# A change to a kernel

A Trainium2 kernel in raw Bass. Each change is traced through the code before it is run; then its result is given, and at the end why.

## The inputs

The reference program's inputs, by name, type and shape:

~~~text
x: float32 [16, 256, 256]
ctx_1024: float32 [16, 256, 256]
L0_xattn_gamma_media: float32 [256]
L0_xattn_beta_media: float32 [256]
L0_xattn_gamma_lat: float32 [256]
L0_xattn_beta_lat: float32 [256]
L0_xattn_Wq: float32 [256, 1024]
L0_xattn_bq: float32 [1024]
L0_xattn_Wkv: float32 [256, 2048]
L0_xattn_bkv: float32 [2048]
L0_xattn_Wo: float32 [1024, 256]
L0_xattn_bo: float32 [256]
L0_ffn_W1: float32 [1024, 256]
L0_ffn_b1: float32 [1024]
L0_ffn_W2: float32 [256, 1024]
L0_ffn_b2: float32 [256]
L0_ffn_scale: float32 []
L1_xattn_Wq_w: float32 [256, 256]
L1_xattn_Wq_b: float32 [256]
L1_xattn_Wk_w: float32 [256, 256]
L1_xattn_Wk_b: float32 [256]
L1_xattn_Wv_w: float32 [256, 256]
L1_xattn_Wv_b: float32 [256]
L1_ffn_Wg: float32 [8, 256, 256]
L1_ffn_Wu: float32 [8, 256, 256]
L1_ffn_Wd: float32 [8, 256, 256]
L1_ffn_Wr: float32 [256, 8]
L1_ffn_temperature: float32 [1]
~~~

## The kernel

This version passes the check below. Parts that the changes do not touch are left out, as marked.

~~~python
import concourse.bass as bass
from concourse import mybir
from contextlib import ExitStack
from dataclasses import dataclass
from typing import Any, Callable
F32 = mybir.dt.float32
F32R = mybir.dt.float32r
ACT = mybir.ActivationFunctionType
ALU = mybir.AluOpType
AX = mybir.AxisListType
P = 128
B = 16
S = 256
D = 256
# ... lines 15 to 17 left out
def f32(ap):
    return ap.bitcast(F32)
class Region:
    def __init__(self, nc, start, size):
        self.nc, self.start, self.top, self.end = nc, start, start, start + size
    def over(self):
        return Region(self.nc, self.start, self.end - self.start)
    def put(self, name, shape, dt=F32, raw=False, odd=None):
        size = 4
        for n in shape[1:]:
            size *= n
        if odd is not None:
            self.top = (self.top - 64 * odd + 127) // 128 * 128 + 64 * odd
        assert self.top + size <= self.end, (name, self.top + size - self.end)
        t = self.nc.alloc_sbuf_tensor_at(name, shape, dt, offset=self.top)
        r = self.nc.alloc_sbuf_tensor_at(name + "_raw", shape, F32, offset=self.top) if raw else None
        self.top += (size + 31) // 32 * 32
# ... lines 35 to 44 stand in the diff
            start += size
@dataclass
class Beside:
    early: Callable
# ... lines 49 to 63 left out
class Order:
    def __init__(self, names, first, before=None, step=0, turn=None):
        self.names, self.first, self.before = names, first, before
        self.step, self.turn = step, turn
# ... lines 68 to 71 left out
    def done(self, name, i):
        if name in self.names[:i]:
            return self.at(len(self.names[:i]) - 1 - self.names[:i][::-1].index(name)) + 1
        back = self.before.index_from_end(name)
        return self.at(-back) + 1
    def index_from_end(self, name):
        return self.names[::-1].index(name) + 1
def latent_attention(nc, ctx, mem, x, ctx_in, x1, g_media, b_media, g_lat, b_lat, Wq, bq, Wkv, bkv, Wo, bo):
    H = 8
    DH = Wq.shape[1] // H
    INNER = H * DH
    KT = 2 * ST
    SK = KT * P
    QSCALE = float(DH) ** -0.5
    RING = 4
    HALF = INNER // 2
    def slot(h, prev, nxt):
# ... lines 89 to 99 left out
        return out + [("T", h, 0), ("T", h, 1)]
    def last_slot(h):
# ... lines 102 to 110 left out
        return out + [("T", h, 0), ("T", h, 1)]
# ... lines 112 to 123 left out
    last = Order(turn_fills(True, False) + [("O", H - 1)], tail_first, Order(loop_names, 0))
    def sem(name):
        return ctx.enter_context(nc.semaphore("a_" + name))
    of = mem.of
    low = of["small"]
# ... lines 129 to 163 left out
    PARTS = ("V0", "K0", "Q0", "V1", "K1", "Q1", "O0", "O1")
    w_in = {part: sem(f"w_in_{part}") for part in PARTS}
    affine_in, c_small, bo_in = sem("affine_in"), sem("c_small"), sem("bo_in")
    consts = sem("consts")
    w_hi, w_lo, bq_ready = sem("w_hi"), sem("w_lo"), sem("bq_ready")
    ring_full, ring_hi, ring_lo = sem("ring_full"), sem("ring_hi"), sem("ring_lo")
    in_x, in_c, in_res = sem("in_x"), sem("in_c"), sem("in_res")
    dve_step, pool_step, took = sem("dve_step"), sem("pool_step"), sem("took")
    var_ready, rstd_ready = sem("var_ready"), sem("rstd_ready")
    ln_ready, lnT_ready, aff_ready, kv_ready = sem("ln_ready"), sem("lnT_ready"), sem("aff_ready"), sem("kv_ready")
    kv_hi = sem("kv_hi")
    sim_full, max_ready, exp_done, inv_ready, prob_ready = (
        sem(n) for n in ("sim_full", "max_ready", "exp_done", "inv_ready", "prob_ready"))
    wo_full, res_ready, x1_ready, x1_out = sem("wo_full"), sem("res_ready"), sem("x1_ready"), sem("x1_out")
# ... lines 178 to 197 left out
    def sync(sp, other):
        def load(part):
# ... lines 200 to 205 left out
            sp.dma_start(weight_part(part)[0], w).then_inc(w_in[part], 16)
# ... lines 207 to 240 left out
    def gpsimd(pool, other):
        def take(s, value):
            pool.wait_ge(s, value)
            pool.sem_inc(took, 1)
# ... lines 245 to 247 left out
        nc.gpsimd.affine_select(out=ident[:], in_=ident[:], compare_op=ALU.not_equal, fill=1.0, base=0,
                                pattern=[[-1, P]], channel_multiplier=1).then_inc(consts, 1)
# ... lines 250 to 260 left out
        def bias_residual(b, prev):
# ... lines 262 to 264 left out
            nc.gpsimd.tensor_tensor(x_res[:], x_res[:], bo_b[:].unsqueeze(1).to_broadcast([P, ST, D]),
                                    ALU.add).then_inc(res_ready, 1)
# ... lines 267 to 289 left out
    def scalar(act, other):
# ... lines 291 to 297 left out
        def weights_high(part):
            act.wait_ge(w_in[part], 16)
            raw, high, _ = weight_part(part)
            nc.scalar.activation(high, raw, ACT.Copy, scale=QSCALE if part[0] == "Q" else 1.0).then_inc(w_hi, 1)
# ... lines 302 to 308 left out
        nc.scalar.activation(bq_s[:], bq_raw[:], ACT.Copy, scale=QSCALE).then_inc(bq_ready, 1)
        act.wait_ge(bq_ready, 1)
        def high_half(order, i):
# ... lines 312 to 323 left out
            elif name[0] == "V":
                nc.scalar.activation(vh[h // KT][:, h % KT, :], bank[:], ACT.Copy).then_inc(ring_hi, 1)
            elif name[0] == "T":
                nc.scalar.activation(pth[:, :, name[2] * P:(name[2] + 1) * P],
                                     bank[:].rearrange("p (k q) -> p k q", k=KT), ACT.Copy).then_inc(ring_hi, 1)
# ... lines 329 to 372 left out
    def vector(dve, other):
        def take(s, value):
            dve.wait_ge(s, value)
            dve.sem_inc(took, 1)
        def norm_stats(b, k):
            src = (c_in, x_in, x_ln)[k]
# ... lines 379 to 389 left out
        def norm_apply(b, k):
            src, dst = ((c_in, c_ln), (x_in, x_ln), (x_ln, x_ln2))[k]
# ... lines 392 to 421 left out
        def low_half(order, i):
# ... lines 423 to 426 left out
            if name[0] == "K":
                nc.vector.scalar_tensor_tensor(ktl[:, h % 2], bank[:], bkv_s[:, 0, h:h + 1], f32(kth[:, h % 2]),
                                               ALU.add, ALU.subtract).then_inc(ring_lo, 1)
# ... lines 430 to 438 left out
            elif name[0] == "T":
                cols = slice(name[2] * P, (name[2] + 1) * P)
                nc.vector.tensor_tensor(ptl[:, :, cols], bank[:].rearrange("p (k q) -> p k q", k=KT),
                                        f32(pth[:, :, cols]), ALU.subtract).then_inc(ring_lo, 1)
            else:
                nc.vector.scalar_tensor_tensor(otl[:, h], bank[:, 0:S], bkv_s[:, 1, h:h + 1], f32(oth[:, h]),
                                               ALU.add, ALU.subtract).then_inc(ring_lo, 1)
# ... lines 446 to 457 left out
        def residual(b):
# ... lines 459 to 461 left out
            nc.vector.tensor_tensor(x_out[:].rearrange("p t d -> p (t d)"), ps_x[:],
                                    x_res[:].rearrange("p t d -> p (t d)"), ALU.add).then_inc(x1_ready, 1)
# ... lines 464 to 517 left out
    def tensor(pe, other):
# ... lines 519 to 542 left out
        def fill(order, i, b):
# ... lines 544 to 548 left out
            if name[0] == "K":
                cols = slice(h * DH, (h + 1) * DH)
                last = product(bank[:], range(DC), lambda c: wkh[:, c, cols], lambda c: wkl[:, c, cols],
                               lambda c: kvh[:, c, :], lambda c: kvl[:, c, :])
            elif name[0] == "Q":
                for j in range(2):
                    cols = slice((2 * h + j) * DH, (2 * h + j + 1) * DH)
                    last = product(bank[:, j * S:(j + 1) * S], range(DC), lambda c: wqh[:, c, cols],
                                   lambda c: wql[:, c, cols], lambda c: kvh[:, c, S:], lambda c: kvl[:, c, S:])
            elif name[0] == "V":
                rows = slice(h % KT * P, (h % KT + 1) * P)
                cols = slice(h // KT * HALF, (h // KT + 1) * HALF)
                last = product(bank[:], range(DC), lambda c: kvh[:, c, rows], lambda c: kvl[:, c, rows],
                               lambda c: wvh[:, c, cols], lambda c: wvl[:, c, cols])
            elif name[0] == "T":
# ... lines 564 to 568 left out
            else:
                pe.wait_ge(ring_lo, order.done(("T", h, ST - 1), i))
                cols = slice(h % KT * DH, (h % KT + 1) * DH)
                last = product(bank[:, 0:S], range(KT), lambda k: vh[h // KT][:, k, cols],
                               lambda k: vl[h // KT][:, k, cols], lambda k: pth[:, k, :], lambda k: ptl[:, k, :])
            last.then_inc(ring_full, 1)
        def project_out(b, order, i, t):
            if t == 0:
                pe.wait_ge(ring_lo, order.done(("O", H - 1), i))
            q = slice(t * P, (t + 1) * P)
# ... lines 579 to 582 left out
        pe.wait_ge(consts, 1)
# ... lines 584 to 625 left out
    def fill_count(h, name):
        at = sum(len(last_slot(k)) for k in range(h))
        return last.at(at + last.names[at:].index(name)) + 1
    names = ("consts", "kv_ready", "x1_ready", "x1_out", "ring_full", "ring_lo", "sim_full", "exp_done", "wo_full", "took")
    sems = dict(zip(names, (consts, kv_ready, x1_ready, x1_out, ring_full, ring_lo, sim_full, exp_done, wo_full, took)))
    return FirstHalf(sync, gpsimd, scalar, vector, tensor, ident, mhalf, (ring, sim, ps_c, ps_x), sems, fill_count)
# ... lines 632 to 638 stand in the diff
    A4 = D // NL
    GOLDEN_CENTER = 1.0 / 2.718281828459045
    GOLDEN_LOWER = 0.5 - 0.2876820724517809
    GOLDEN_UPPER = 0.5
    QSCALE = float(D) ** -0.5
    BANK = {("H", 0): 0, ("H", 1): 1, ("H", 2): 2, ("H", 3): 3, "Y0": 0, "Y1": 1, "V": 2, "B": 0,
            "Q": 1, "S": 3, "T": 0, "A": 2, "O": 1, "C": 3, "R": 0}
    def sem(name):
        return ctx.enter_context(nc.semaphore("b_" + name))
    of = {name: region if name == "low" else region.over() for name, region in mem.of.items()}
    def put(region, name, shape, dt=F32, raw=False, odd=None):
        return of[region].put("b_" + name, shape, dt, raw, odd)
    w1h, (w1_raw, w1l) = put("low", "w1h", [P, DC, HID], F32R, odd=1), put(
        "low", "w1l", [P, DC, HID], F32R, raw=True, odd=1)
# ... lines 653 to 659 stand in the diff
    row_eps, row_rstd = put("low", "row_eps", [ROWS, 1]), put("low", "row_rstd", [ROWS, 1])
    b2_b, bv_b = put("low", "b2_b", [P, D]), put("low", "bv_b", [P, D])
    b1_s = put("low", "b1_s", [P, HC])
    bqk_raw, bqk = put("low", "bqk_raw", [P, 2, DC]), put("low", "bqk", [P, 2, DC, 2], F32R)
# ... lines 664 to 667 left out
    index = put("low", "index", [P, E])
# ... lines 669 to 672 left out
    x1_s, ln = put("inputs", "x1_s", [P, ST, D]), put("inputs", "ln", [P, ST, D])
    xth, xtl = (put("inputs", n, [P, DC, S], F32R, odd=0) for n in ("xth", "xtl"))
    gel = [put("inputs", "gel", [P, ST * S])[:]]
    pr = put("inputs", "pr", [P, ST, S])
    gel.append(pr[:].rearrange("p t s -> p (t s)"))
    x2_s = put("inputs", "x2_s", [P, ST, D])
    HROW = S + 16
    hh, hl = (put("w_values", n, [P, HC, HROW], F32R, odd=0) for n in ("hh", "hl"))
    Q, V, PT = (slice(n, n + 3, 2) for n in (1, 4, 5))
    mh, (wk_raw, ml) = put("w_queries", "mh", [P, DC, D], F32R, odd=1), put("w_queries", "ml", [P, DC, D], F32R, raw=True,
                                                                        odd=1)
    wvh, (wv_raw, wvl) = put("w_queries", "wvh", [P, DC, D], F32R, odd=1), put(
        "w_queries", "wvl", [P, DC, D], F32R, raw=True, odd=1)
    cth, (wq_raw, ctl) = put("w_queries", "cth", [P, DC, S], F32R, odd=0), put(
        "w_queries", "ctl", [P, DC, S], F32R, raw=True, odd=0)
    once = {"K": (wk_raw, mh, ml), "Q": (wq_raw, cth, ctl), "V": (wv_raw, wvh, wvl)}
    v_b, rt = put("w_queries", "v_b", [P, D]), put("w_queries", "rt", [P, S])
    wr = put("w_queries", "wr", [P, DC, P], F32R)
# ... lines 691 to 704 left out
        raw, low = put(HOME[e], f"wel{e}", [P, 3, DC, D], F32R, raw=True, odd=1)
# ... lines 706 to 711 left out
    OWN = {("H", 0): ps_c, ("H", 1): ps_x, ("H", 2): ps_c, ("H", 3): ps_x, "Y0": ps_c, "Y1": ps_x, "A": ps_c,
           "M": ps_c, "UV": ps_x, "B": ps_x, "V": ps_c, "Q": ps_x, "S": ps_c, "T": ps_x, "O": ps_x}
    def bank(n, name):
        return OWN[name] if isinstance(n, int) and n == 0 and name in OWN else ring[BANK[name]]
    small_in = sem("small_in")
    w1_in, w2_in, wqkv_in = sem("w1_in"), sem("w2_in"), sem("wqkv_in")
    expert_in = [sem(f"expert_in{e}") for e in range(E)]
    warm_hi, warm_lo = sem("warm_hi"), sem("warm_lo")
# ... lines 720 to 727 stand in the diff
    consts = sem("consts")
    def of_each(what, names):
        return {n: sem(f"{what}_{n if isinstance(n, str) else n[0] + str(n[1])}") for n in names}
    full = of_each("full", [n for n in BANK if n not in ("Y0", "Y1")])
    hi = of_each("hi", [n for n in BANK if n not in ("Y0", "Y1", "O")])
    lo = of_each("lo", [n for n in BANK if n not in ("Y0", "Y1")])
    x1_in, x1_biased, x2_ready, x2_biased = (sem(n) for n in ("x1_in", "x1_biased", "x2_ready", "x2_biased"))
    y_full = sem("y_full")
    ct_in, ct_hi, ct_lo = sem("ct_in"), sem("ct_hi"), sem("ct_lo")
    stats_ready, var_ready, rstd_ready, ln_ready, veps_ready = (
        {w: sem(f"{n}_{w}") for w in "ABC"}
        for n in ("stats_ready", "var_ready", "rstd_ready", "ln_ready", "veps_ready"))
    gel_ready, max_ready = sem("gel_ready"), sem("max_ready")
    gate_full, up_full, silu_done, he_ready, he_hi, he_lo, down_full, acc_ready = (
        sem(n) for n in ("gate_full", "up_full", "silu_done", "he_ready", "he_hi", "he_lo", "down_full", "acc_ready"))
    sig_ready, dist_ready, exps_ready, wts_ready = (
        sem(n) for n in ("sig_ready", "dist_ready", "exps_ready", "wts_ready"))
    route_step = sem("route_step")
    took = first.sems["took"]
    out_done = sem("out_done")
# ... lines 748 to 756 left out
    def w2_rows(tile):
        return tile[:, 0:W2ROW * HC].rearrange("p (c z) -> p c z", z=W2ROW)[:, :, 0:D]
    def w_piece(w, q, tile):
# ... lines 760 to 762 left out
        return w2_rows(tile).rearrange("p (m two) d -> p two m d", two=2)[:, a, :, b * 2 * A4:(b + 1) * 2 * A4]
    W = {"1": (w1_raw, w1h, w1l), "2": (w2_raw, w2h, w2l)}
    def rank_one(w, q, k):
        a, b = divmod(q, 2)
# ... lines 767 to 773 stand in the diff
    WARM_AT = {2: 0, 3: 1, 4: 2, 5: 2, 6: 3, 7: 4}
    def warm_in(slot):
        return [e for e, s in WARM_AT.items() if s == slot]
    x1_t = x1.rearrange("b (t p) d -> b p t d", p=P)
    out_t = out.rearrange("b (t p) d -> b p t d", p=P)
    x1_r = x1.rearrange("b (g r) d -> b g r d", r=ROWS)[:, 0]
    z_t, z_two = z, z.rearrange("b (r two) d -> b two r d", two=2)
    ct_t = ctxT.rearrange("b (c p) s -> b p c s", p=P)
    def sync(sp):
        def take(s, value):
            sp.wait_ge(s, value)
            sp.sem_inc(took, 1)
        def rows_load(n):
# ... lines 787 to 794 stand in the diff
            for c in range(DC):
                sp.dma_start(odd_raw[:, c, :], z_two[n, 1][:, c * P:(c + 1) * P].rearrange("r p -> p r"),
                             allow_slow_non_contiguous=True).then_inc(spread_in, 16)
# ... lines 798 to 800 left out
        def early(h):
            for dst, src in ((b1_s[:], b1), (bqk_raw[:, 0, :], bq), (bqk_raw[:, 1, :], bk)):
                sp.dma_start(dst, src).then_inc(small_in, 16)
            for dst, src in ((b2_b, b2), (bv_b, bv)):
                sp.dma_start(dst[:], src.to_broadcast([P, D])).then_inc(small_in, 16)
            sp.dma_start(lscale[:], scale.to_broadcast([P, 1])).then_inc(small_in, 16)
# ... lines 807 to 813 left out
        def beside(h, done):
# ... lines 815 to 819 left out
            if done == "input":
                take(lo["H", 2], 1)
# ... lines 822 to 825 left out
                take(x2_ready, 1)
# ... lines 827 to 832 left out
                sp.wait_ge(first.sems["ring_full"], first.fill_count(7, ("T", 7, 1)))
# ... lines 834 to 841 left out
        def rest():
            sp.sem_inc(out_done, 16)
            def turn(t, chain, more, more2, warm):
                if more2:
                    rows_load(t + 2)
                if more:
                    take(ct_lo, t + 1)
                    sp.dma_start(ct_raw[:], ct_t[t + 1]).then_inc(ct_in, 16)
                    take(x2_ready, t + 1)
                    sp.dma_start(x1_s[:], x1_t[t + 1]).then_inc(x1_in, 16)
                if more2:
                    rows_spread(t + 2)
                take(acc_ready, t * E + 2)
# ... lines 855 to 858 left out
    def gpsimd(pool):
        def take(s, value):
            pool.wait_ge(s, value)
            pool.sem_inc(took, 1)
        def rstd_of(n, w):
            take(var_ready[w], n + 1)
            nc.gpsimd.tensor_scalar(veps[:], mv[:, :, 1], EPS, 1.0, ALU.add, ALU.mult).then_inc(veps_ready[w], 1)
            pool.wait_ge(veps_ready[w], n + 1)
            nc.gpsimd.tensor_tensor(rstd[:], veps[:], mhalf[:], ALU.pow).then_inc(rstd_ready[w], 1)
        def bias_x1(n):
            pool.wait_ge(ln_ready["A"], n + 1)
            nc.gpsimd.tensor_tensor(x1_s[:], x1_s[:], b2_b[:].unsqueeze(1).to_broadcast([P, ST, D]), ALU.add)\
                .then_inc(x1_biased, 1)
        def bias_x2(n):
            pool.wait_ge(ln_ready["B"], n + 1)
            nc.gpsimd.tensor_tensor(x2_s[:], x2_s[:], bv_b[:].unsqueeze(1).to_broadcast([P, ST, D]),
                                    ALU.add).then_inc(x2_biased, 1)
# ... lines 876 to 879 left out
        def rows_rstd(n):
            take(row_step, n * 2 + 2)
            nc.gpsimd.tensor_scalar(row_eps[:], row_mv[:, 1:2], EPS, 1.0, ALU.add, ALU.mult).then_inc(row_rstd_step, 1)
            pool.wait_ge(row_rstd_step, n * 2 + 1)
            nc.gpsimd.tensor_tensor(row_rstd[:], row_eps[:], mhalf[0:ROWS, 0:1], ALU.pow).then_inc(row_rstd_step, 1)
        def odd_scaled(n):
            take(spread_in, n * 48 + 48)
            nc.gpsimd.tensor_scalar(odd[:], odd_raw[:], lscale, 1.0, ALU.mult, ALU.mult).then_inc(odd_ready, 1)
            take(odd_ready, n + 1)
        def update(n, w, q):
            if n > 0:
                take(full["H", 3] if w == "1" else y_full, n if w == "1" else n * ST)
            for k in range(2):
                part, row, by = rank_one(w, q, k)
                last = nc.gpsimd.tensor_scalar(part, row, by, 1.0, ALU.mult, ALU.mult)
            last.then_inc(w_made[w], 1)
# ... lines 896 to 907 stand in the diff
            nc.gpsimd.tensor_tensor(low, raw, f32(high), ALU.subtract).then_inc(w_lo[w], 1)
        def expert_low(e):
            for j in range(3):
                pool.wait_ge(warm_hi, 3 * e + 3)
                pool.wait_ge(warm_lo, 3 * e + j)
                raw, dh, dl = expert_piece(e, j)
                nc.gpsimd.tensor_tensor(dl, raw, f32(dh), ALU.subtract).then_inc(warm_lo, 1)
        def early(h):
            if h == 4:
# ... lines 917 to 923 stand in the diff
                rows_rstd(0)
            if h == 3:
                odd_scaled(0)
                update(0, "1", 0)
                update(0, "1", 1)
            if h == 4:
                update(0, "1", 2)
                update(0, "1", 3)
                weights_added(0, "1")
            if h == 5:
                rows_rstd(1)
                update(0, "2", 0)
                update(0, "2", 1)
            if h == 6:
                update(0, "2", 2)
                update(0, "2", 3)
                weights_added(0, "2")
            if h == 7:
                weight_low(0, "1", 0)
                weight_low(0, "1", 1)
        def beside(h, done):
            if (h, done) == (0, "begin"):
                rstd_of(0, "A")
            if (h, done) == (0, "probs"):
                weight_low(0, "1", 2)
                weight_low(0, "1", 3)
                bias_x1(0)
            if (h, done) == (1, "probs"):
                for q in range(4):
                    weight_low(0, "2", q)
            if (h, done) == (2, "probs"):
                odd_scaled(1)
            if (h, done) == (3, "probs"):
# ... lines 957 to 963 stand in the diff
                nc.gpsimd.tensor_copy(bk_wide, f32(bqk[:, 1]).unsqueeze(3).to_broadcast([P, DC, 2, P]))\
                    .then_inc(consts, 1)
                update(1, "1", 0)
                update(1, "1", 1)
            if (h, done) == (4, "begin"):
                rstd_of(0, "B")
            if (h, done) == (4, "probs"):
# ... lines 971 to 974 left out
                update(1, "1", 2)
                update(1, "1", 3)
                weights_added(1, "1")
                update(1, "2", 0)
            if (h, done) == (5, "probs"):
                bias_x1(1)
                for q in range(1, 4):
                    update(1, "2", q)
                weights_added(1, "2")
            if (h, done) == (6, "probs"):
                rows_rstd(2)
            if (h, done) == (7, "probs"):
                rstd_of(0, "C")
                for q in range(4):
                    weight_low(1, "1", q)
        def rest():
            def turn(t, chain, more, more2, warm):
                if more:
                    odd_scaled(t + 1)
# ... lines 994 to 1015 stand in the diff
        def update(n, w, q):
            act.wait_ge(odd_ready, n + 1)
            if w == "1":
                act.wait_ge(full["H", 3], n)
            else:
                act.wait_ge(y_full, n * ST)
            for k in range(2):
                part, row, by = rank_one(w, q, k)
# ... lines 1024 to 1032 stand in the diff
            nc.scalar.activation(high[:], raw[:], ACT.Copy).then_inc(wqkv_hi, 1)
        def folded_high():
            act.wait_ge(m_full, 2)
            nc.scalar.activation(mh[:], halves(OWN["M"]), ACT.Copy, scale=QSCALE).then_inc(wqkv_hi, 1)
# ... lines 1037 to 1042 left out
        def expert_high(e, j):
            act.wait_ge(expert_in[e], 3 * 16)
            raw, high, _ = expert_piece(e, j)
            nc.scalar.activation(high, raw, ACT.Copy).then_inc(warm_hi, 1)
        def context_high(t):
            act.wait_ge(ct_in, t * 16 + 16)
            raw = gel[0].rearrange("p (c s) -> p c s", c=DC) if isinstance(t, int) and t == 0 else ct_raw[:]
            nc.scalar.activation(cth[:], raw, ACT.Copy).then_inc(ct_hi, 1)
# ... lines 1051 to 1053 left out
        def hidden_high(i, e):
            act.wait_ge(he_ready, i * E + e + 1)
            nc.scalar.activation(heh[:, e % 2].rearrange("p c s -> p (c s)"), act_e[:, e % 2, :], ACT.Copy)\
                .then_inc(he_hi, 1)
        def gelu_high(t, n):
# ... lines 1059 to 1066 left out
            act.wait_ge(gel_ready, t * (HC // 2) + n + 1)
            nc.scalar.activation(hh[:, 2 * n:2 * n + 2, 0:S], gel[n % 2].rearrange("p (c s) -> p c s", c=2),
                                 ACT.Copy).then_inc(hi["H", n], 1)
        def copy_high(n, name, dst):
            act.wait_ge(full[name], n + 1)
            nc.scalar.activation(dst, halves(bank(n, name)), ACT.Copy).then_inc(hi[name], 1)
# ... lines 1073 to 1089 left out
        def r_copy(t):
            act.wait_ge(full["R"], 2 * t + 1)
            nc.scalar.activation(rt[:], ring[BANK["R"]][:, 0:S], ACT.Copy).then_inc(hi["R"], 1)
        def tanh_high(t):
            act.wait_ge(lo["R"], t + 1)
            nc.scalar.activation(sig[:], dist[:], ACT.Tanh, scale=thalf[:, 0:1]).then_inc(hi["R"], 1)
        def routing_exps(t):
            act.wait_ge(dist_ready, t + 1)
            nc.scalar.activation(wz[:], dist[:], ACT.Exp, scale=-1.0 / 0.1).then_inc(exps_ready, 1)
            nc.scalar.activation(fb[:], dist[:], ACT.Exp, scale=-1.0 / 0.3).then_inc(exps_ready, 1)
        def early(h):
            if h == 7:
                act.wait_ge(small_in, 16 * 8)
# ... lines 1103 to 1108 stand in the diff
        def beside(h, done):
            if (h, done) == (0, ("V", 5)):
                act.wait_ge(w_ready, 4)
                copy_high(0, "A", xth[:])
                for q in range(4):
                    weight_high(0, "2", q)
# ... lines 1115 to 1118 left out
            if (h, done) == (1, ("T", 1, 1)):
# ... lines 1120 to 1124 left out
            if (h, done) == (3, ("T", 3, 1)):
# ... lines 1126 to 1132 left out
            if (h, done) == (4, ("T", 4, 1)):
# ... lines 1134 to 1138 left out
            if (h, done) == (5, ("T", 5, 1)):
                softmax_exps(0)
            if (h, done) == (6, ("O", 5)):
                copy_high(0, "T", hh[:, PT, 0:S])
# ... lines 1143 to 1148 stand in the diff
                for j in range(3):
                    expert_high(0, j)
            if (h, done) == (8, ("O", 7)):
                for q in range(4):
                    weight_high(1, "2", q)
# ... lines 1154 to 1160 left out
        def rest():
            def turn(t, chain, more, more2, warm):
                i = t - 1
                def experts(slot):
                    for e in warm_in(slot) if warm else ():
# ... lines 1166 to 1177 left out
                experts(1)
                silu(i, 2)
                if chain:
                    context_high(t)
# ... lines 1182 to 1200 stand in the diff
                    row_shift_sums(t)
# ... lines 1202 to 1236 stand in the diff
                    weight_high(t + 1, "2", 2)
                    weight_high(t + 1, "2", 3)
                if chain:
                    tanh_high(t)
            sections_of(act, turn)
        return Beside(early, ahead, beside, rest)
    def vector(dve):
        def take(s, value):
            dve.wait_ge(s, value)
            dve.sem_inc(took, 1)
        def norm_stats(n, w, src):
            for k in range(ST):
                last = nc.vector.bn_stats(stats[:, k, :], src[:, k, :])
            last.then_inc(stats_ready[w], 1)
            take(stats_ready[w], n + 1)
# ... lines 1252 to 1254 left out
        def norm_apply(n, w, src):
            dve.wait_ge(rstd_ready[w], n + 1)
            for k in range(ST):
                last = nc.vector.tensor_scalar(ln[:, k, :], src[:, k, :], mv[:, k, 0:1], rstd[:, k:k + 1],
                                               ALU.subtract, ALU.mult)
            last.then_inc(ln_ready[w], 1)
        def rows_stats(n):
            dve.wait_ge(rows_in, n * 16 + 16)
            nc.vector.bn_stats(row_stats[:], first_rows[:]).then_inc(row_step, 1)
            take(row_step, n * 2 + 1)
            nc.vector.bn_aggr(row_mv[:], row_stats[:]).then_inc(row_step, 1)
        def rows_apply(n):
            dve.wait_ge(row_rstd_step, n * 2 + 2)
            nc.vector.tensor_scalar(first_rows[:], first_rows[:], row_mv[:, 0:1], row_rstd[:], ALU.subtract, ALU.mult)\
                .then_inc(rows_ready, 1)
        def weight_low(n, w, q):
            dve.wait_ge(w_hi[w], n * 4 + q + 1)
            raw, high, low = (w_piece(w, q, tile) for tile in W[w])
            nc.vector.tensor_tensor(low, raw, f32(high), ALU.subtract).then_inc(w_lo[w], 1)
# ... lines 1274 to 1277 left out
        def folded_biases():
            dve.wait_ge(m_full, 1)
            nc.vector.tensor_scalar(v_b[:], OWN["UV"][:, 0:D], QSCALE, None, ALU.mult)
            nc.vector.tensor_reduce(sums[:], OWN["UV"][:, D:D + 6].rearrange("p (n z) -> p n z", z=2), AX.X, ALU.add)\
# ... lines 1282 to 1289 left out
        def expert_low(e, j):
            dve.wait_ge(warm_hi, 3 * e + j + 1)
            if e > 1:
                dve.wait_ge(warm_lo, 3 * e + j)
            raw, dh, dl = expert_piece(e, j)
            nc.vector.tensor_tensor(dl, raw, f32(dh), ALU.subtract).then_inc(warm_lo, 1)
# ... lines 1296 to 1308 left out
        def weigh(i, e):
# ... lines 1310 to 1315 left out
            for k in range(ST):
                last = nc.vector.scalar_tensor_tensor(acc[:, k, :], ps_d[e % 2][:, k * D:(k + 1) * D],
                                                      wts[:, k, e:e + 1], (x2_s if e == 0 else acc)[:, k, :],
                                                      ALU.mult, ALU.add)
# ... lines 1320 to 1345 left out
            nc.vector.tensor_reduce(nmax[:], halves(bank(t, "S")), AX.X, ALU.max, negate=True)\
# ... lines 1347 to 1372 left out
        def distances(t):
            dve.wait_ge(hi["R"], 2 * t + 2)
            nc.vector.tensor_scalar(sig[:], sig[:], 0.5, 0.5, ALU.mult, ALU.add).then_inc(sig_ready, 1)
# ... lines 1376 to 1442 left out
        def beside(h, done):
# ... lines 1444 to 1455 left out
            if (h, done) == (1, ("T", 1, 1)):
# ... lines 1457 to 1461 left out
            if (h, done) == (3, ("T", 3, 1)):
# ... lines 1463 to 1476 left out
            if (h, done) == (4, ("T", 4, 1)):
# ... lines 1478 to 1482 left out
            if (h, done) == (5, ("T", 5, 1)):
# ... lines 1484 to 1487 left out
            if (h, done) == (6, ("O", 5)):
                copy_low(0, "T", hl[:, PT, 0:S], hh[:, PT, 0:S])
            if (h, done) == (6, ("T", 6, 1)):
                copy_low(1, "A", xtl[:], xth[:])
                rows_apply(2)
            if (h, done) == (7, ("T", 7, 1)):
                third_residual(0)
                norm_stats(0, "C", x2_s)
                for j in range(2):
                    expert_low(0, j)
            if (h, done) == (8, ("O", 7)):
                norm_apply(0, "C", x2_s)
                expert_low(0, 2)
            if (h, done) == (8, "residual"):
                copy_low(0, "C", xcl[:], xch[:])
                for j in range(3):
                    expert_low(1, j)
# ... lines 1505 to 1508 left out
                for q in range(4):
                    weight_low(1, "2", q)
        def rest():
            def turn(t, chain, more, more2, warm):
# ... lines 1513 to 1521 stand in the diff
                        gelu_low(t, n)
                    if n + 1 < 4:
                        routing(i, n + 1)
# ... lines 1525 to 1527 left out
                    context_low(t)
                hidden_low(i, 2)
                if chain:
# ... lines 1531 to 1539 stand in the diff
                hidden_low(i, 3)
                if chain:
                    copy_low(t, "V", hl[:, V, 0:S], hh[:, V, 0:S])
# ... lines 1543 to 1551 stand in the diff
                hidden(i, 4)
                hidden_low(i, 4)
                if chain:
                    queries_low(t)
                weigh(i, 3)
                if more2:
                    rows_stats(t + 2)
                if more:
# ... lines 1560 to 1563 left out
                if warm:
                    for j in range(3):
                        expert_low(6, j)
# ... lines 1567 to 1571 left out
                if chain:
                    copy_low(t, "T", hl[:, PT, 0:S], hh[:, PT, 0:S])
                if warm:
                    for j in range(3):
                        expert_low(7, j)
                hidden(i, 6)
# ... lines 1578 to 1583 stand in the diff
                weigh(i, 5)
# ... lines 1585 to 1604 stand in the diff
    def tensor(pe):
        def product(out, parts, left_h, left_l, right_h, right_l):
            for n, part in enumerate(parts):
                lh, ll, rh, rl = left_h(part), left_l(part), right_h(part), right_l(part)
# ... lines 1609 to 1619 left out
        def h_fill(t, n):
            cd = halves(bank(t, ("H", n)))
            for k in range(2):
                cols = slice((2 * n + k) * P, (2 * n + k + 1) * P)
                last = product(cd[:, k, :], range(DC), lambda c: w1h[:, c, cols], lambda c: w1l[:, c, cols],
                               lambda c: xth[:, c, :], lambda c: xtl[:, c, :])
            last.then_inc(full["H", n], 1)
        def y_fill(t, k):
            q = slice(k * P, (k + 1) * P)
            product(bank(t, f"Y{k}")[:, 0:D], range(HC), lambda c: hh[:, c, q], lambda c: hl[:, c, q],
                    lambda c: w2_rows(w2h)[:, c, :], lambda c: w2_rows(w2l)[:, c, :]).then_inc(y_full, 1)
        def fold():
# ... lines 1632 to 1642 left out
            for k in range(DC):
                cols = slice(k * P, (k + 1) * P)
                last = product(cd[:, k, :], range(DC), lambda c: cth[:, c, cols], lambda c: ctl[:, c, cols],
                               lambda c: mh[:, c, :], lambda c: ml[:, c, :])
            last.then_inc(m_full, 1)
        def q_fill(t):
            cd = halves(bank(t, "Q"))
            for k in range(DC):
                cols = slice(k * P, (k + 1) * P)
                last = product(cd[:, k, :], range(DC), lambda c: mh[:, c, cols], lambda c: ml[:, c, cols],
                               lambda c: xth[:, c, :], lambda c: xtl[:, c, :])
            last.then_inc(full["Q"], 1)
        def v_fill(t):
            cd = halves(bank(t, "V"))
            for k in range(ST):
                q = slice(k * P, (k + 1) * P)
# ... lines 1659 to 1661 left out
        def s_fill(t):
            cd = halves(bank(t, "S"))
            for k in range(ST):
                q = slice(k * P, (k + 1) * P)
# ... lines 1666 to 1668 left out
        def t_fill(t):
            pe.wait_ge(hi["S"], t + 1)
            cd = halves(bank(t, "T"))
# ... lines 1672 to 1674 left out
            last.then_inc(full["T"], 1)
        def o_fill(t):
            pe.wait_ge(lo["T"], t + 1)
            cd = halves(bank(t, "O"))
            for k in range(ST):
                q = slice(k * P, (k + 1) * P)
# ... lines 1681 to 1695 left out
        def into(ps, w, e):
            for k in range(2):
                cols = slice(k * P, (k + 1) * P)
# ... lines 1699 to 1722 left out
        def beside(h, done):
# ... lines 1724 to 1745 left out
            if (h, done) == (4, ("K", 6)):
                pe.wait_ge(x2_ready, 1)
                pe.wait_ge(wqkv_lo, 3)
                pe.wait_ge(consts, 4)
# ... lines 1750 to 1783 left out
        def rest():
            pe.wait_ge(first.sems["x1_ready"], B)
            def turn(t, chain, more, more2, warm):
# ... lines 1787 to 1843 left out
                if more:
# ... lines 1845 to 1893 left out
def kernel(x, ctx_1024, L0_xattn_gamma_media, L0_xattn_beta_media, L0_xattn_gamma_lat, L0_xattn_beta_lat, L0_xattn_Wq,
           L0_xattn_bq, L0_xattn_Wkv, L0_xattn_bkv, L0_xattn_Wo, L0_xattn_bo, L0_ffn_W1, L0_ffn_b1, L0_ffn_W2,
           L0_ffn_b2, L0_ffn_scale, L1_xattn_Wq_w, L1_xattn_Wq_b, L1_xattn_Wk_w, L1_xattn_Wk_b, L1_xattn_Wv_w,
           L1_xattn_Wv_b, L1_ffn_Wg, L1_ffn_Wu, L1_ffn_Wd, L1_ffn_Wr, L1_ffn_temperature):
    import numpy as np
    import concourse.bacc as bacc
    from concourse.bass_utils import run_bass_kernel_spmd
    def arr(a):
        return np.asarray(a)
    def cols(a):
# ... lines 1904 to 1920 stand in the diff
        arrays["in_" + name] = a
        aps[name] = nc.dram_tensor("in_" + name, a.shape, mybir.dt.from_np(a.dtype), kind="ExternalInput").ap()
    out = nc.dram_tensor("out_x", (B, S, D), F32, kind="ExternalOutput").ap()
# ... lines 1924 to 1928 left out
~~~

## The check

Each version is built for the chip and then run in the instruction-level simulator with its race detector on. The run must end, and the outputs must be finite and agree with the reference within bounds. A version can fail by a data race, a semaphore race, a deadlock, NaN or inf, wrong values, a read of memory that it has not written, or a refusal by the build. The simulator fills memory that was never written with NaN and refuses most reads of bytes that still belong to an earlier tile.

## Change 1, to the kernel above

~~~diff
--- before.py
+++ after.py
@@ -35,10 +35,10 @@
         return (r, t) if raw else t
 KB = 1024
 class Memory:
-    SIZES = (("low", 50688 - 1024), ("small", 1664), ("inputs", 14 * KB), ("w_values", 17 * KB), ("w_queries", 16 * KB + 128),
+    SIZES = (("low", 50688), ("small", 1664), ("inputs", 14 * KB), ("w_values", 17 * KB), ("w_queries", 16 * KB + 128),
              ("values0", 16 * KB + 128), ("w_keys", 24 * KB + 128), ("scores", 24 * KB + 128),
              ("values1", 48 * KB + 128), ("probs", 8 * KB), ("rows", 4 * KB))
-    def __init__(self, nc, start=2176):
+    def __init__(self, nc, start=1152):
         self.of = {}
         for name, size in self.SIZES:
             self.of[name] = Region(nc, start, size)
@@ -632,7 +632,7 @@
 W2ROW = D + 16
 def ffn_attention_experts(nc, ctx, mem, first, x1, z, ctxT, out, W1T, b1, W2T, b2, scale, Wq, bq, Wk, bk, WvT, bv, Wg, Wu,
                           Wd, Wr, temp):
-    HID = W1T.shape[1]
+    HID = W1T.shape[2]
     HC = HID // P
     E = Wg.shape[0]
     NL = 4
@@ -653,7 +653,7 @@
     w2h, (w2_raw, w2l) = put("low", "w2h", [P, W2ROW * HC], F32R, odd=1), put(
         "low", "w2l", [P, W2ROW * HC], F32R, raw=True, odd=1)
     ROWS = 32
-    first_rows = put("low", "first_rows", [ROWS, D])
+    first_rows, turned_rows = put("low", "first_rows", [ROWS, D]), put("low", "turned_rows", [ROWS, D])
     even_b, odd_raw, odd = put("low", "even_b", [P, 2 * NL, D]), put("low", "odd_raw", [P, DC, 2 * NL]), put(
         "low", "odd", [P, DC, 2 * NL])
     row_stats, row_mv = put("low", "row_stats", [ROWS, 6]), put("low", "row_mv", [ROWS, 2])
@@ -720,8 +720,8 @@
     w_misc, w_ready = sem("w_misc"), sem("w_ready")
     w_in = {"1": w1_in, "2": w2_in}
     w_made, w_hi, w_lo = ({w: sem(f"{n}_{w}") for w in "12"} for n in ("w_made", "w_hi", "w_lo"))
-    rows_in, row_step, row_rstd_step, rows_ready, rows_out, spread_in, odd_ready = (sem(n) for n in (
-        "rows_in", "row_step", "row_rstd_step", "rows_ready", "rows_out", "spread_in", "odd_ready"))
+    rows_in, row_step, row_rstd_step, rows_ready, rows_turned, rows_out, spread_in, odd_ready = (sem(n) for n in (
+        "rows_in", "row_step", "row_rstd_step", "rows_ready", "rows_turned", "rows_out", "spread_in", "odd_ready"))
     wqkv_hi, wqkv_lo = sem("wqkv_hi"), sem("wqkv_lo")
     m_full, uv_step = sem("m_full"), sem("uv_step")
     shift_in, shift_ready = sem("shift_in"), sem("shift_ready")
@@ -767,7 +767,7 @@
         i, piece = 2 * b + k, w_piece(w, q, W[w][0])
         if w == "1":
             return piece[:, k * D:(k + 1) * D], even_b[:, i, :], odd[:, a, i:i + 1]
-        return (piece[:, :, k * A4:(k + 1) * A4], even_b[:, NL + i, :].rearrange("p (a m) -> p m a", m=NL),
+        return (piece[:, :, k * A4:(k + 1) * A4], even_b[:, NL + i, :].rearrange("p (m a) -> p m a", m=NL),
                 odd[:, a, NL + i:NL + i + 1])
     def expert_piece(e, j):
         return [w[e][:, j].rearrange("p c d -> p (c d)") for w in (we_raw, weh, wel)]
@@ -787,8 +787,11 @@
             sp.dma_start(first_rows[:], x1_r[n]).then_inc(rows_in, 16)
         def rows_spread(n):
             take(rows_ready, n + 1)
-            sp.dma_start(z_t[n], first_rows[1:1 + 4 * NL, :]).then_inc(rows_out, 16)
-            take(rows_out, n * 16 + 16)
+            sp.dma_start(z_t[n, 0:2 * NL], first_rows[1:1 + 2 * NL, :]).then_inc(rows_out, 16)
+            sp.dma_start(z_two[n, 1, NL:2 * NL], first_rows[2 + 2 * NL:2 + 4 * NL:2, :]).then_inc(rows_out, 16)
+            take(rows_turned, n + 1)
+            sp.dma_start(z_two[n, 0, NL:2 * NL], turned_rows[1 + 2 * NL:1 + 4 * NL:2, :]).then_inc(rows_out, 16)
+            take(rows_out, n * 48 + 48)
             if not (isinstance(n, int) and n == 0):
                 take(w_made["2"], n * 4)
             sp.dma_start(even_b[:], z_two[n, 0].unsqueeze(0).to_broadcast([P, 2 * NL, D])).then_inc(spread_in, 16)
@@ -896,12 +899,10 @@
         def weights_added(n, w):
             take(w_made[w], n * 4 + 4)
             if w == "1":
-                dst, src = w1_raw[:], W1T.rearrange("(c p) n -> p c n", p=P)
+                dst, src = w1_raw[:].rearrange("p c n -> p (c n)"), W1T.rearrange("p c n -> p (c n)")
             else:
-                dst, src = w2_rows(w2_raw), W2T.rearrange("(c p) d -> p c d", p=P)
-            half = dst.shape[1] // 2
-            for c in (slice(0, half), slice(half, 2 * half)):
-                pool.dma_start(dst[:, c], src[:, c], accum_op=ALU.add).then_inc(w_in[w], 16)
+                dst, src = w2_raw[:], W2T.rearrange("p c d -> p (c d)")
+            pool.dma_start(dst, src, accum_op=ALU.add, max_dma_last_dim=HC * W2ROW * 2).then_inc(w_in[w], 16)
         def weight_low(n, w, q):
             take(w_hi[w], n * 4 + q + 1)
             raw, high, low = (w_piece(w, q, tile) for tile in W[w])
@@ -917,7 +918,10 @@
                 for e in range(E):
                     last = nc.gpsimd.memset(index[:, e:e + 1], float(e))
                 last.then_inc(consts, 1)
-                pool.wait_ge(consts, 1)
+                for c in range(HC):
+                    last = nc.gpsimd.memset(f32(w2_raw[:, c * W2ROW + D:(c + 1) * W2ROW]), 0.0)
+                last.then_inc(consts, 1)
+                pool.wait_ge(consts, 2)
                 pool.wait_ge(small_in, 16 * 8)
         def ahead(h):
             if h == 1:
@@ -957,7 +961,7 @@
                 pool.wait_ge(first.sems["ring_full"], first.fill_count(2, ("Q", 3)))
                 nc.gpsimd.memset(f32(wr[:]), 0.0).then_inc(consts, 1)
                 pool.wait_ge(w_ready, 4)
-                pool.wait_ge(consts, 2)
+                pool.wait_ge(consts, 3)
                 nc.gpsimd.tensor_copy(wr[:, :, 0:2 * E].rearrange("p c (z e) -> p c z e", z=2), f32(wr_two[:]))\
                     .then_inc(consts, 1)
                 pool.wait_ge(full["H", 3], 1)
@@ -994,22 +998,24 @@
                 if warm:
                     expert_low(2)
                     expert_low(3)
+                    expert_low(4)
                 if chain:
                     rstd_of(t, "B")
+                if more:
+                    weights_added(t + 1, "1")
+                if chain:
                     row_shifts(t)
                     bias_x2(t)
-                if more:
-                    weights_added(t + 1, "1")
+                if warm:
+                    expert_low(5)
+                if more:
                     rstd_of(t + 1, "A")
+                    weights_added(t + 1, "2")
                     bias_x1(t + 1)
                     if more2:
                         rows_rstd(t + 2)
-                    weights_added(t + 1, "2")
                 if chain:
                     rstd_of(t, "C")
-                if more:
-                    for q in range(4):
-                        weight_low(t + 1, "1", q)
             sections_of(pool, turn)
         return Beside(early, ahead, beside, rest)
     def scalar(act):
@@ -1024,9 +1030,13 @@
                 last = nc.scalar.activation(part, row, ACT.Copy, scale=by)
             last.then_inc(w_made[w], 1)
         def weight_high(n, w, q):
-            act.wait_ge(w_in[w], n * 32 + 32)
+            act.wait_ge(w_in[w], n * 16 + 16)
             raw, high, _ = (w_piece(w, q, tile) for tile in W[w])
             nc.scalar.activation(high, raw, ACT.Copy).then_inc(w_hi[w], 1)
+        def rows_in_order(n):
+            act.wait_ge(rows_ready, n + 1)
+            nc.scalar.activation(turned_rows[:].rearrange("r (m a) -> r m a", m=NL),
+                                 first_rows[:].rearrange("r (a m) -> r m a", m=NL), ACT.Copy).then_inc(rows_turned, 1)
         def attention_weight_high(name):
             act.wait_ge(wqkv_in, 3 * 16)
             raw, high, _ = once[name]
@@ -1103,6 +1113,10 @@
                 nc.scalar.activation(bqk[:, :, :, 0], bqk_raw[:], ACT.Copy).then_inc(w_misc, 1)
                 nc.scalar.activation(wr_two[:, :, 0, :], wr_raw[:], ACT.Copy).then_inc(w_misc, 1)
         def ahead(h):
+            if h == 3:
+                rows_in_order(0)
+            if h == 7:
+                rows_in_order(1)
             if h >= 6:
                 weight_high(0, "1", 2 * h - 12)
                 weight_high(0, "1", 2 * h - 11)
@@ -1143,6 +1157,7 @@
             if (h, done) == (6, ("T", 6, 1)):
                 copy_high(1, "A", xth[:])
             if (h, done) == (7, ("O", 6)):
+                rows_in_order(2)
                 for q in range(4):
                     weight_high(1, "1", q)
             if (h, done) == (7, ("T", 7, 1)):
@@ -1182,19 +1197,19 @@
                 hidden_high(i, 2)
                 experts(2)
                 if more:
-                    update(t + 1, "1", 0)
-                    update(t + 1, "1", 1)
+                    for q in range(4):
+                        update(t + 1, "1", q)
                 silu(i, 3)
                 hidden_high(i, 3)
                 if chain:
                     copy_high(t, "V", hh[:, V, 0:S])
                 experts(3)
                 if more:
-                    update(t + 1, "1", 2)
+                    update(t + 1, "2", 0)
                 if chain:
                     copy_high(t, "B", xth[:])
                 if more:
-                    update(t + 1, "1", 3)
+                    update(t + 1, "2", 1)
                 silu(i, 4)
                 hidden_high(i, 4)
                 if chain:
@@ -1202,35 +1217,35 @@
                     queries_high(t)
                 experts(4)
                 if more:
-                    update(t + 1, "2", 0)
-                    update(t + 1, "2", 1)
+                    update(t + 1, "2", 2)
+                    update(t + 1, "2", 3)
                 silu(i, 5)
                 if chain:
                     softmax_exps(t)
                 hidden_high(i, 5)
                 if more:
-                    update(t + 1, "2", 2)
-                    update(t + 1, "2", 3)
+                    weight_high(t + 1, "1", 0)
+                    weight_high(t + 1, "1", 1)
                 if chain:
                     copy_high(t, "T", hh[:, PT, 0:S])
                 silu(i, 6)
                 hidden_high(i, 6)
                 if more:
                     copy_high(t + 1, "A", xth[:])
-                    weight_high(t + 1, "1", 0)
-                    weight_high(t + 1, "1", 1)
+                    weight_high(t + 1, "1", 2)
+                    weight_high(t + 1, "1", 3)
                 silu(i, 7)
                 hidden_high(i, 7)
                 if more:
-                    weight_high(t + 1, "1", 2)
+                    weight_high(t + 1, "2", 0)
                 if chain:
                     c_high(t)
                 if more:
-                    weight_high(t + 1, "1", 3)
-                    weight_high(t + 1, "2", 0)
                     weight_high(t + 1, "2", 1)
                 if chain:
                     r_copy(t)
+                if more2:
+                    rows_in_order(t + 2)
                     silu(t, 0)
                     hidden_high(t, 0)
                 if more:
@@ -1513,9 +1528,10 @@
                 i = t - 1
                 hidden(i, 1)
                 routing(i, 0)
+                if chain and not warm:
+                    weight_low(t, "2", 2)
                 hidden_low(i, 1)
                 if chain and not warm:
-                    weight_low(t, "2", 2)
                     weight_low(t, "2", 3)
                 for n in range(HC // 2):
                     if chain:
@@ -1531,9 +1547,6 @@
                     second_residual(t)
                     norm_stats(t, "B", x2_s)
                 weigh(i, 1)
-                if warm:
-                    for j in range(3):
-                        expert_low(4, j)
                 if chain:
                     norm_apply(t, "B", x2_s)
                 hidden(i, 3)
@@ -1543,9 +1556,6 @@
                 weigh(i, 2)
                 if chain:
                     copy_low(t, "B", xtl[:], xth[:])
-                if warm:
-                    for j in range(3):
-                        expert_low(5, j)
                 if more:
                     dve.wait_ge(x1_in, t * 16 + 32)
                     norm_stats(t + 1, "A", x1_s)
@@ -1578,6 +1588,8 @@
                 if chain:
                     third_residual(t)
                     norm_stats(t, "C", x2_s)
+                if more:
+                    weight_low(t + 1, "1", 0)
                 hidden_low(i, 6)
                 if more:
                     copy_low(t + 1, "A", xtl[:], xth[:])
@@ -1585,20 +1597,28 @@
                 if chain:
                     norm_apply(t, "C", x2_s)
                 hidden(i, 7)
+                if more:
+                    weight_low(t + 1, "1", 1)
                 hidden_low(i, 7)
+                if more:
+                    weight_low(t + 1, "1", 2)
                 if chain:
                     copy_low(t, "C", xcl[:], xch[:])
                 if more2:
                     rows_apply(t + 2)
                 weigh(i, 6)
                 weigh(i, 7)
+                if more:
+                    weight_low(t + 1, "1", 3)
                 if chain:
                     hidden(t, 0)
                     scores_sum(t)
+                if more:
+                    weight_low(t + 1, "2", 0)
+                if chain:
                     hidden_low(t, 0)
                     distances(t)
                 if more:
-                    weight_low(t + 1, "2", 0)
                     weight_low(t + 1, "2", 1)
             sections_of(dve, turn)
         return Beside(early, ahead, beside, rest)
@@ -1904,17 +1924,20 @@
         return arr(a).reshape(-1, P).T
     def row(a):
         return arr(a).reshape(1, -1)
+    def padded(a):
+        chunks = arr(a).reshape(-1, P, a.shape[1]).transpose(1, 0, 2)
+        return np.pad(chunks, ((0, 0), (0, 0), (0, W2ROW - a.shape[1])))
     group_a = dict(
         g_media=cols(L0_xattn_gamma_media), b_media=cols(L0_xattn_beta_media), g_lat=cols(L0_xattn_gamma_lat),
         b_lat=cols(L0_xattn_beta_lat), Wq=arr(L0_xattn_Wq), bq=cols(L0_xattn_bq), Wkv=arr(L0_xattn_Wkv),
         bkv=arr(L0_xattn_bkv).reshape(2, -1, P).transpose(2, 0, 1), Wo=arr(L0_xattn_Wo), bo=row(L0_xattn_bo))
     group_b = dict(
-        W1T=arr(L0_ffn_W1).T, b1=cols(L0_ffn_b1), W2T=arr(L0_ffn_W2).T, b2=row(L0_ffn_b2), scale=row(L0_ffn_scale),
+        W1T=arr(L0_ffn_W1).T.reshape(-1, P, L0_ffn_W1.shape[0]).transpose(1, 0, 2), b1=cols(L0_ffn_b1), W2T=padded(arr(L0_ffn_W2).T), b2=row(L0_ffn_b2), scale=row(L0_ffn_scale),
         Wq1=arr(L1_xattn_Wq_w), bq1=cols(L1_xattn_Wq_b), Wk1=arr(L1_xattn_Wk_w), bk1=cols(L1_xattn_Wk_b),
         WvT=arr(L1_xattn_Wv_w).T, bv1=row(L1_xattn_Wv_b), Wg=arr(L1_ffn_Wg), Wu=arr(L1_ffn_Wu), Wd=arr(L1_ffn_Wd),
         Wr=arr(L1_ffn_Wr), temp=row(L1_ffn_temperature))
     tokens = dict(x=arr(x), ctx_in=arr(ctx_1024), ctxT=arr(ctx_1024).transpose(0, 2, 1))
-    nc = bacc.Bacc("TRN2", target_bir_lowering=False, num_devices=1, dynamic_dma_scratch_size=2048)
+    nc = bacc.Bacc("TRN2", target_bir_lowering=False, num_devices=1, dynamic_dma_scratch_size=1024)
     arrays, aps = {}, {}
     for name, a in {**tokens, **group_a, **group_b}.items():
         a = np.ascontiguousarray(a)
~~~

### Trace

1. The hunks, in order.
- Memory: "low" grows from 49664 to 50688 bytes, and `start` falls from 2176 to 1152.
- HID is now read from `W1T.shape[2]`.
- `turned_rows` [32, 256] is new in "low".
- Semaphore `rows_turned` is new.
- `rank_one` for w "2" reads even_b as `(m a)`.
- `rows_spread`: three stores to z, and rows_out counts 48 per turn.
- `weights_added`: one accumulating DMA per weight, over whole flat rows, 16 per turn.
- Pool `early(4)`: zero memset of the w2_raw pads, with one more `consts` increment. Two Pool waits on consts move to 2 and 3.
- Pool `rest`: expert_low(4) and (5) arrive, weights_added moves, weight_low "1" leaves.
- ACT: weight_high waits 16 per turn, `rows_in_order` is new, updates and weight_high move earlier, and two lines are added after `r_copy(t)`.
- DVE: weight_low "1" arrives, expert_low 4 and 5 leave.
- Host: W1T and W2T become [P, chunk, n], W2 is padded to 272, and scratch falls to 1024.

2. Space. 2176 + 49664 = 51840 and 1152 + 50688 = 51840, so every later region starts where it did. `turned_rows` takes 256 * 4 = 1024 bytes, exactly the growth of "low". Both starts are multiples of 128 (17 and 9), so the `odd` placements keep their remainders. The start moves by 1024, as the scratch does. The sum closes.

3. Shapes of the weights. W1T becomes [128, DC, HID], so `shape[2]` is HID. `range(HC // 2)` indexes H 0 to 3, so HC = 8 and HID = 1024. `"p c n -> p (c n)"` gives 2048 columns on both sides. W2T is [128, 8, 272], flat 2176, which matches w2_raw at W2ROW * HC = 2176. The accumulate is still issued from Pool, which the Trainium skill's DMA page requires. How `max_dma_last_dim` splits the rows is not printed.

4. Are the W2 pads written before the accumulate reads them? The loop memsets columns c*272+256 to (c+1)*272 for c = 0 to 7, and `pool.wait_ge(consts, 2)` follows in the same block. The first weights_added(0, "2") is in `ahead(6)`. `weight_low` touches only `[:, :, 0:D]`, so the pads stay zero, and zero is what is added. Closed by that wait.

5. Does the row reordering preserve the values? rows_in_order gives turned[m*64+a] = first[a*4+m]. The new view reads even_b at m*64+a, the value the old `(a m)` view gave. In z, rows 0 to 7 come from first_rows 1 to 8. Odd z rows 9, 11, 13, 15 come from first_rows 10, 12, 14, 16. Even z rows 8, 10, 12, 14 come from turned_rows 9, 11, 13, 15. All 16 rows are covered, and `odd` reads only unturned rows.

6. Can turned_rows be overwritten while still being stored? rows_in_order(n+1) waits for rows_ready n+2. That comes through rows_rstd and rows_stats from rows_load(n+1), which SP issues after `take(rows_out, n * 48 + 48)`. The same chain protects first_rows, since SP has by then also passed rows_turned n+1. The three 16-increments sum to 48, so the full count is awaited. Where SP calls rows_spread in the first half is left out.

7. The increments of `consts`. Before: index 1, wr memset 2, wr copy 3, bk_wide copy 4. Now: index 1, pads 2, wr memset 3, wr copy 4, bk_wide copy 5. Pool's waits became 2 and 3. In `tensor`, `beside` at (4, ("K", 6)) still has `pe.wait_ge(consts, 4)`. That value used to mean that bk_wide was complete; now it arrives with the wr copy.

8. Can TensorE therefore read bk_wide too early? The bk_wide copy also waits for full["H", 3], so it trails the fourth increment. Its reader is left out, as are the lines after this PE wait. `x2_ready` at 1 comes from DVE, and no printed chain runs from the bk_wide copy to it. A data race here is possible, but it rests on an unseen read and on no hidden chain through Pool and DVE.

9. weight_high counts: one DMA gives 16, so `n * 16 + 16` agrees with weights_added. For t+1 in `rest`, Pool issues "1" and then "2" after `take(w_made[w], n * 4 + 4)`. ACT makes all four "1" updates after hidden_high(i, 2) and the "2" updates before silu(i, 5), so before the first weight_high. The increments precede the waits.

10. weight_low "1" moves from Pool to DVE, with `dve.wait_ge(w_hi[w], n * 4 + q + 1)`. ACT produces q 0 and 1 before hidden_high(i, 6), and q 2 and 3 before silu(i, 7). DVE calls q 0 before hidden_low(i, 6), q 1 after hidden(i, 7), q 2 after hidden_low(i, 7) and q 3 after weigh(i, 7). ACT needs no later DVE step for these, so no cycle appears.

11. The ACT lines after `r_copy(t)`. Before, the block was `if chain:` with `r_copy(t)`, `silu(t, 0)` and `hidden_high(t, 0)`. The added `if more2:` and `rows_in_order(t + 2)` stand between r_copy and silu at the same indentation. So `silu(t, 0)` and `hidden_high(t, 0)` now lie under `more2`. Is more2 true whenever chain is?

12. more2 guards `rows_load(t + 2)`, that is x1 row t+2, and B = 16. At t = 13, row 15 exists and silu(13, 0) is issued. At t = 14, row 16 does not exist, so more2 is false, while batch 14 still has its chain. `rows_rstd(t + 2)` under `more2` agrees. The body of sections_of is left out, but x1_r has no sixteenth index. For t = 14 ACT omits both calls.

13. What waits for them? DVE still has `if chain: hidden(t, 0)` and `hidden_low(t, 0)`. he_hi and he_ready count i * E + e + 1, with E = 8: `act.wait_ge(he_ready, i * E + e + 1)`. The body of hidden is left out, but silu_done is the semaphore for its input. With silu(14, 0) absent, hidden(14, 0) stays short of 113; ACT's next silu in order is silu(14, 1), in the next turn.

14. Does that later silu rescue it? Even with expert 1's increment, hidden_high(14, 1) waits for 114, but hidden(14, 1) on DVE needs one silu more. ACT issues that only after hidden_high. The omitted hidden_high also leaves he_hi one short for hidden_low. ACT and DVE wait on each other for ever. The same omission recurs at t = 15.

15. Weighing. The missing silu and hidden_high at t = 14 stop the run on every schedule. The stale `consts` value of 4 would be met earlier in time, and a detector may report it as a race on bk_wide, but its read is unseen and some ordering through Pool may cover it. The certain fault ranks first: the version is expected to hang near the end of the second half, with a data race as the main alternative.

Verdict before the run: it deadlocks (chance of passing: 3 in 100).

### Result

The version failed with a data race.

~~~text
RaceCondition: Single-core race (core 0)
READ(b_xth_132) without proper synchronization with prior op WRITE(b_xth_132) which is Pool instruction #423, but this READ is only synchronized with Pool instructions through #422.
Prior Instruction I-917 :  PL TensorCopy wait:S[b_full_H3]>=1 out=[dt.float32r@b_xth_132_set:[[512, 128], [1, 512]]] in=[dt.float32@b_bqk_120_set+4:[[8, 128], [1, 4], [0, 128]]]  update:S[b_consts]++1
Current Instruction I-7207 :  PE Matmult wait:S[b_consts]>=4 out=[dt.float32@ps_x_set:[[512, 128], [1, 256]]] in=[dt.float32r@b_cth_145_set:[[512, 128], [1, 256]], dt.float32r@b_xth_132_set:[[512, 128], [1, 128]]] start_tensor_calc=True stop_tensor_calc=False tile_size=(128, 128) tile_position=(0, 0) 
~~~

## Trying a fix

Steps 7 and 8 found this fault. PE I-7207 reads b_xth_132 after `S[b_consts]>=4`, but Pool I-917 makes the fifth increment; Pool is ordered only through #422, not #423. The PE wait needs 5. Steps 11 to 14 name another slip, mended too.

~~~diff
--- before.py
+++ after.py
@@ -1247,4 +1247,5 @@
                 if more2:
                     rows_in_order(t + 2)
+                if chain:
                     silu(t, 0)
                     hidden_high(t, 0)
@@ -1767,5 +1768,5 @@
                 pe.wait_ge(x2_ready, 1)
                 pe.wait_ge(wqkv_lo, 3)
-                pe.wait_ge(consts, 4)
+                pe.wait_ge(consts, 5)
                 fold()
             if (h, done) == (4, ("O", 3)):
~~~

The fifth `consts` increment is the `bk_wide` copy itself, so PE now waits for the write that the message names. The added `if chain:` returns `silu(t, 0)` and `hidden_high(t, 0)` to turn 14 and later chained turns, where `more2` is false. No count or space changes. The remaining risk is a stale count in a left-out line or a race in the moved weight work; a pass is more likely than not. Chance of passing: 80 in 100.

The patched version passed the check.

The pass confirms that the wait for 5 closes the reported race; the patched version was not run on a chip. It cures the fault: `bk_wide` is the fifth increment, and TensorE again waits for what the passing kernel made it wait for. No overlap of that kernel and no part of the change is given up. The sentence "No count or space changes" holds for space and for the increments of `consts`, but the awaited count goes from 4 to 5, and the `if chain:` hunk restores the increments of the two calls at turn 14 and after. The `if chain:` hunk was not run alone, so its need is read from the code. No further printed wait on `consts` is stale.

## Why change 1 failed

The rule comes from the code: a count on `consts` names an operation only while the number of increments ahead of it stays fixed. In the passing kernel `bk_wide` was the last of four, and `pe.wait_ge(consts, 4)` asked for all four.

The second slip has its own rule: a call must run for every batch for which a step waits for it. `silu(t, 0)` and `hidden_high(t, 0)` on ACT serve DVE's `hidden(t, 0)` and `hidden_low(t, 0)`, which stand under `if chain:`.

A chip can be harmed: engines are ordered only by semaphores, so TensorE may read old bytes in `xth`. How often is not run.

The trace in hindsight. Step 7 found the cause exactly, and step 8 named TensorE reading `bk_wide` early. Step 8 then held it to "rests on an unseen read and on no hidden chain", and step 15 ranked it below the hang. The printed count was strong evidence, though the read itself is not printed. The wait stands at `(4, ("K", 6))`, far ahead of t = 14, so the race is met first. Pool's wait for `full["H", 3]` orders the copy after TensorE's fill, not before its read.

Step 14 said that ACT and DVE wait for ever and step 15 called that fault certain, but the place of `hidden_high(i, 1)` before `silu(i, 2)` and the body of `silu` are left out. The misplaced calls of steps 11 and 12 are a real second fault in the failing version. The patched version lacks it: an added `if chain:` takes them back. That it hangs is not run.

To carry over. When a change adds an increment to a counting semaphore, recount every wait on it on every engine, and treat an unchanged wait that now stops short of the operation its reader needs as a race, unless another chain of waits orders the two. Rank it by where that wait stands in the run.
